# A change to a kernel

A Trainium2 kernel in raw Bass. Each change is traced through the code before it is run; then its result is given, and at the end why.

## The inputs

From the reference program:

~~~python
kernel_name = 'mk_prb_d2_jaxref_r4_2d0a06'
~~~

The reference program's inputs, by name, type and shape:

~~~text
L0_attn_seq_embeddings: float32 [8, 1024, 256]
L0_attn_in_proj_w: float32 [1024, 256]
L0_attn_conv_w: float32 [512, 1, 4]
L0_attn_conv_b: float32 [512]
L0_attn_x_proj_w: float32 [96, 512]
L0_attn_dt_proj_w: float32 [512, 64]
L0_attn_dt_proj_b: float32 [512]
L0_attn_A_log: float32 [512, 16]
L0_attn_D: float32 [512]
L0_attn_out_proj_w: float32 [256, 512]
L0_attn_ffn_w1: float32 [1024, 256]
L0_attn_ffn_b1: float32 [1024]
L0_attn_ffn_w2: float32 [256, 1024]
L0_attn_ffn_b2: float32 [256]
L0_ffn_scores: float32 [1024, 8]
L0_ffn_expert_weights: float32 [1024, 2]
L0_ffn_top_experts: int32 [1024, 2]
L0_ffn_w1: float32 [256, 2048]
L0_ffn_w2: float32 [2048, 256]
L1_attn_qkv_w: float32 [256, 768]
L1_attn_qkv_b: float32 [768]
L1_attn_w1_write: float32 [256, 64]
L1_attn_w2_write: float32 [256, 64]
L1_attn_w1_read: float32 [256, 64]
L1_attn_w2_read: float32 [256, 64]
L1_attn_memv_w: float32 [256, 256]
L1_attn_memv_b: float32 [256]
L1_attn_memg_w: float32 [256, 16]
L1_attn_memg_b: float32 [16]
L1_attn_mem_scale: float32 [16]
L1_attn_out_w: float32 [256, 256]
L1_attn_out_b: float32 [256]
L1_attn_J: float32 [6, 6]
L1_attn_decays: float32 [16]
L1_ffn_W1: float32 [1024, 256]
L1_ffn_b1: float32 [1024]
L1_ffn_W2: float32 [256, 1024]
L1_ffn_b2: float32 [256]
L1_ffn_scale: float32 []
~~~

## The kernel

This version passes the check below. Parts that the changes do not touch are left out, as marked.

~~~python
from contextlib import ExitStack
import concourse.bass as bass
from concourse import mybir
F32 = mybir.dt.float32
F32R = mybir.dt.float32r
BF16 = mybir.dt.bfloat16
ALU = mybir.AluOpType
ACT = mybir.ActivationFunctionType
AX_X = mybir.AxisListType.X
P = 128
B, S, D = 8, 1024, 256
NT = S // P
KD = D // P
HALF = 512
NC = S // HALF
TC = HALF // P
DI, NS, DTR, NCONV = 512, 16, 64, 4
MI = DI // P
FF = 1024
MF = FF // P
ME = 2048 // P
H, DH, NG = 16, 16, 8
VC = 2 * (DH + 1)
VW = 64
SLOTS = 3
VP = 32
VC1 = DH + 1
NPQ = 21
FCH = 3
FR = 7 * H
# ... lines 31 to 39 left out
    at, out = 0, {}
# ... lines 41 to 47 left out
def ring_plan(units, orders=None):
    plan, owner, turn = {}, {}, {"a": {}, "v": {}}
    for name, _, drainers in units if orders is None else ():
        for who in drainers:
# ... lines 52 to 54 left out
        for who, order in orders.items():
# ... lines 56 to 58 left out
    for n, (name, banks, drainers) in enumerate(units):
        need = {"a": 0, "v": 0}
        for bank in banks:
            for who, k in owner.get(bank, {}).items():
                need[who] = max(need[who], k)
        mine = {who: turn[who][name] for who in drainers}
        for bank in banks:
            owner[bank] = mine
        assert name not in plan
        plan[name] = (banks, n + 1, need, mine)
# ... lines 69 to 88 left out
MD = MI // ND
# ... lines 90 to 93 left out
DECAY_BANKS = (2, 3, 4, 5)
SIDE_BANKS = (6, 7)
MOE_BANKS = (2, 3, 4)
W_SLOTS = 6
# ... lines 98 to 141 left out
    at, out = 0.0, []
    for i in range(NH + 2):
        at = max(at, float(i * STEPS))
        for unit in side_units(i):
# ... lines 146 to 152 left out
def put(table, at, task, end=NH * STEPS):
# ... lines 154 to 209 left out
    for unit in prelude_units() + [u for u, _, _ in SIDE]:
# ... lines 211 to 217 left out
def max_chunks():
    return [(it, ch) for it in range(NT) for ch in range(it // TC + 1)]
def exp_chunks():
    return [(jt, ch) for ch in range(NC) for jt in range(TC * (ch + 1))]
def max_width(it, ch):
# ... lines 223 to 237 stand in the diff
        width = 2 * exp_width(jt, ch)
        if at + width > RING_COLS:
            at = 0
        need = max([n // 2 + 1 for n, (a, w, _) in enumerate(plan) if n >= len(plan) - 24 and a < at + width
                    and at < a + w], default=0)
        plan.append((at, width, need))
        at += width
    return plan
EXPS_AT = exps_plan()
# ... lines 247 to 421 stand in the diff
    ctx = ExitStack()
    with ctx:
        def sb(name, shape, dt=F32, where=ctx):
            return where.enter_context(nc.sbuf_tensor(name, shape, dt))
        def sem(name):
            return ctx.enter_context(nc.semaphore(name))
# ... lines 428 to 431 left out
        def place(at, *buffers):
# ... lines 433 to 460 left out
        xm1, delta1, du1, h0, _ = place(
            par1_at, ("xm1", [P, MI, HALF]), ("delta1", [P, MI, HALF]), ("du1", [P, MI, HALF]), ("h0", [P, MF, HALF]))
        yT, _ = place(raw_at, ("yT", [P, MI, HALF]))
        moe2, moe_h, _ = place(par1_at, ("moe2", [P, ME, D]), ("moe_h", [P, 3, HALF]))
        moe1, _ = place(par1_at + 3 * MI * HALF * 4, ("moe1", [P, KD, ME * P]))
        xm, delta, du, gate = (xm0, xm1), (delta0, delta1), (du0, du1), (gate0, gate1)
# ... lines 467 to 469 left out
        (w_l1, x_row, xn1, xT, ident_b, mask_b, ln1_stats, ln1_mv, ln1_rstd, l1_at) = place(
            arena_at, ("w_l1", [P, W_COLS - L0_COLS]), ("x_row", [P, NT, D]), ("xn1", [P, NT, D]),
            ("xT", [P, 2, KD, S + 1]), ("ident_b", [P, P], BF16), ("mask_b", [P, P], BF16),
            ("ln1_stats", [P, NT, 6]), ("ln1_mv", [P, NT, 2]), ("ln1_rstd", [P, NT]))
        assert arena_at + 4 * (W_COLS - L0_COLS) <= after_scan
        def weight(name, k=None):
            a, b = W_AT[name]
            v = w_l0[:, a:b] if b <= L0_COLS else w_l1[:, a - L0_COLS:b - L0_COLS]
# ... lines 478 to 492 stand in the diff
            ("feat_r", [P, TC, NPQ * H]), ("gsum", [FR, FCH, 1 + HALF]))
        linesT, jlines, _ = place(lines_at, ("linesT", [6 * H, HALF]), ("jlines", [P, TC, H, 6]))
        square, _ = place(lines_at, ("square", [P, TC, 2 * H, 6]))
        prod = xn1[0:FR, 0:FCH * HALF // D, :].rearrange("p a d -> p (a d)").rearrange("p (c n) -> p c n", c=FCH)
        g1, g2, h_at = place(body_at, ("g1", [P, KD, FF]), ("g2", [P, MF, D]))
        h1, _ = place(h_at, ("h1", [P, MF, HALF]))
        zT, _ = place(h_at, ("zT", [P, KD, S]))
        ps = ctx.enter_context(nc.psum_tensor("ps", [P, 8, 512], F32))
# ... lines 501 to 562 left out
        ring_filled = sem("ring_filled")
        drained_a = sem("drained_a")
        drained_v = sem("drained_v")
        xn_done = sem("xn_done")
# ... lines 567 to 572 stand in the diff
        outer_done = sem("outer_done")
        lines_read = sem("lines_read")
        lines_sq = sem("lines_sq")
        lines_sqrt = sem("lines_sqrt")
# ... lines 577 to 599 left out
        def claim(plan, unit):
            banks, _, need, _ = plan[unit]
# ... lines 602 to 606 left out
        def full(eng, plan, unit):
            banks, ready, _, _ = plan[unit]
            eng.wait_ge(ring_filled, ready)
            return ps[:, banks[0]:banks[-1] + 1, :].rearrange("p b n -> p (b n)")
        def drained(eng, plan, unit, who):
            eng.wait_ge(drained_a if who == "a" else drained_v, plan[unit][3][who])
# ... lines 613 to 632 left out
        def wide(ap, middle):
# ... lines 634 to 648 left out
        def _(sp):
# ... lines 650 to 696 left out
            sp.wait_ge(x_kept, 16 * B)
            end_round(sp, 1, leader=True)
            plan = L1_PLAN
            sp.wait_ge(setup1_p, 1)
            for task in SP_ORDER:
# ... lines 702 to 720 stand in the diff
                        for who in "av":
                            drained(sp, plan, ("qk", n // 4, i, NC - 1), who)
# ... lines 723 to 729 stand in the diff
                            j = 2 * (n % 4) + half
                            for r, part in enumerate(order):
                                src = hi if part == "h" else lo
                                row = 64 * half + DH * r
                                sp.dma_start(dst[row:row + DH, slot, :].bitcast(F32),
                                             src[DH * j:DH * (j + 1), :].bitcast(F32)).then_inc(signal[slot], 16)
                elif kind == "maxima":
                    for who in "av":
                        drained(sp, plan, ("mt", n), who)
                    for row, part in ((48, neg_hi), (49, neg_lo)):
                        sp.dma_start(qs[row:128:64, n % SLOTS, :].bitcast(F32).rearrange("h (i t) -> h i t", i=NT),
                                     part.bitcast(F32)).then_inc(neg_in[n % SLOTS], 16)
                elif kind == "resid":
                    if n:
                        sp.wait_ge(out_left, 16 * (NT // 2) * n)
                    sp.dma_start(x_row[:, :, :], resid[n + 1].rearrange("(t p) d -> p t d", p=P)).then_inc(resid_in, 16)
# ... lines 746 to 753 left out
        def _(pe):
            mm, tp = nc.tensor.matmul, nc.tensor.transpose
# ... lines 756 to 761 left out
            def side(unit):
                kind, j = unit[0], unit[1]
                bank = claim(L0_PLAN, unit)
                half = slice((j % NC) * HALF, (j % NC + 1) * HALF)
# ... lines 766 to 946 left out
            def dense(unit):
# ... lines 948 to 967 left out
                elif kind == "pb":
                    t, w = unit[2], weight("tb", KD)
                    for k in range(KD):
                        mm(bank[:, 0:D], xT[:, b % 2, k, tokens(t)], w[:, k, 0:D], start=(k == 0), stop=(k == KD - 1),
                           skip_group_check=True)
# ... lines 973 to 999 left out
                elif kind == "zt":
                    c, k = unit[2:]
                    pe.wait_ge(z_done, NG * (b + 1))
                    for tt in range(TC):
                        last = tp(bank[:, tt * P:(tt + 1) * P], z[:, b % 2, TC * c + tt, k * P:(k + 1) * P], ident)
                elif kind == "wo":
                    w = weight("out", KD)
                    drained(pe, plan, ("zt", b, 2 * unit[2] // TC, KD - 1), "a")
                    for j in range(2):
                        t = 2 * unit[2] + j
                        for k in range(KD):
                            last = mm(bank[:, j * D:(j + 1) * D], zT[:, k, t * P:(t + 1) * P], w[:, k, :],
# ... lines 1012 to 1026 stand in the diff
                    for k in range(KD):
                        last = mm(bank, g1[:, k, m * P:(m + 1) * P], xT[:, b % 2, k, tokens(TC * c, HALF)],
                                  start=(k == 0), stop=(k == KD - 1))
                elif kind == "o":
                    c, tt = unit[2:]
                    drained(pe, plan, ("e2", b, MF // 2 - 1), "v")
                    pe.wait_ge(gelu1_done, NC * b + c + 1)
                    for m in range(MF):
                        last = mm(bank[:, 0:D], h1[:, m, tt * P:(tt + 1) * P], g2[:, m, :], start=(m == 0),
                                  stop=(m == MF - 1))
                last.then_inc(ring_filled, 1)
            for unit in PE_ORDER:
                if unit[0] in ("sm", "mt", "st", "pv", "ot"):
                    attend(unit)
# ... lines 1041 to 1044 left out
        def _(act):
            def f(out_, in_, func, **kw):
                return nc.scalar.activation(out_, in_, func, **kw)
# ... lines 1048 to 1055 left out
            def norm_tile(b, t):
                act.wait_ge(scale_done, b + 1)
                act.wait_ge(offset_done, b + 1)
                f(x_row0[:, t, :], x_row0[:, t, :], ACT.Identity, scale=ln_rstd[:, t:t + 1],
                  bias=ln_shift[:, t:t + 1]).then_inc(norm_done, 1)
# ... lines 1061 to 1149 left out
            banks = len(DECAY_BANKS)
            for k in range(NH * STEPS):
# ... lines 1152 to 1163 left out
                f(state_bank(k), delta[j % 2][:, e * MD + d, :], ACT.Exp,
                  scale=neg_a[:, (e * MD + d) * NS + n:(e * MD + d) * NS + n + 1]).then_inc(decay_done, 1)
# ... lines 1166 to 1172 left out
            for task in ACT_ORDER:
                kind, n = task[0], task[1]
                if kind == "st":
                    both = full(act, plan, task).rearrange("p (i n) -> p i n", i=2)[:, :, 0:exp_width(*task[2:])]
                    at, width, used = EXPS_AT[EXP_AT[task[1:]]]
                    if used:
                        act.wait_ge(pt_read, used)
                    f(exps[:, at:at + width].rearrange("p (i n) -> p i n", i=2), both, ACT.Exp,
                      scale=float(DH) ** -0.5).then_inc(drained_a, 1)
                elif kind == "mt":
                    bank = full(act, plan, task)
                    if n:
                        act.wait_ge(neg_in[(n - 1) % SLOTS], 32 * ((n - 1) // SLOTS + 1))
                    f(neg_hi, bank[0:2 * NT, 0:P], ACT.Copy, scale=-1.0).then_inc(drained_a, 1)
                elif kind == "turn":
                    ch = task[2]
                    act.wait_ge(pt_read, UNITS // 2 * n + (TC // 2 if ch == 0 else UNITS // 2))
                    if n and ch == 0:
                        full(act, plan, ("ot", n - 1))
                    f(oT[:, ch * HALF:(ch + 1) * HALF], ps[:, PV_BANK, :], ACT.Copy).then_inc(oT_done, 1)
# ... lines 1193 to 1198 stand in the diff
                elif kind == "qk":
                    i, c = task[2:]
                    bank = full(act, plan, task)
                    for g in range(4 * n - SLOTS, 4 * n) if n and i + c == 0 else ():
                        act.wait_ge(q_in[g % SLOTS], loads(g, True))
                        act.wait_ge(k_in[g % SLOTS], loads(g, False))
                    col = 2 * i + n % 2
                    f((q_hi, k_hi)[i][:, c * HALF:(c + 1) * HALF], bank, ACT.Identity,
                      bias=param("qkb")[:, col:col + 1]).then_inc(drained_a, 1)
# ... lines 1208 to 1242 left out
        def _(dve):
# ... lines 1244 to 1371 left out
            scale, rate = param("scale"), param("decay")[0:FR, :]
            by_head = "p (h d) -> p h d"
            def attend(e):
                kind, g = e[0], e[1]
                h = 2 * (g % NG)
                if kind == "sm":
                    it, ch = e[2:]
# ... lines 1379 to 1399 left out
            for task in DVE_ORDER:
# ... lines 1401 to 1403 left out
                elif kind == "stats":
                    dve.wait_ge(x_loaded, 16 * (b + 1))
                    for t in (2 * task[2], 2 * task[2] + 1):
                        V.bn_stats(ln1_stats[:, t, :], xn1[:, t, :]).then_inc(stats_seen, 1)
                elif kind == "spread":
# ... lines 1409 to 1412 left out
                    V.tensor_scalar(ln1_rstd[:, :], ln1_mv[:, :, 1], EPS, None, ALU.add).then_inc(ln_var, 1)
                elif kind == "inverse":
                    dve.wait_ge(ln_sqrt, b + 1)
                    link("v", V.reciprocal(ln1_rstd[:, :], ln1_rstd[:, :]))
                elif kind == "normal":
# ... lines 1418 to 1423 stand in the diff
                    drained(dve, plan, task, "a")
                    V.scalar_tensor_tensor((q_lo, k_lo)[i][:, half], bank, param("qkb")[:, col:col + 1],
                                           (q_hi, k_hi)[i][:, half].bitcast(F32), ALU.add, ALU.subtract)\
                        .then_inc(drained_v, 1)
                elif kind == "pa":
# ... lines 1429 to 1432 left out
                    V.tensor_tensor(into[:, :, 0:DH], bank[:, 0:D].rearrange(by_head, h=H),
                                    param("vb").rearrange(by_head, h=H), ALU.add).then_inc(vals_done, 1)
                    V.tensor_tensor(gate_in[:, t, :], bank[:, 448:464], param("mgb"), ALU.add).then_inc(drained_v, 1)
# ... lines 1436 to 1464 left out
                elif kind == "fw":
# ... lines 1466 to 1470 left out
                        V.tensor_copy(gsum[:, ch, 0:1], gsum[:, ch, HALF:HALF + 1]).then_inc(gsum_set, 1)
                    dve.wait_ge(gsum_set, (b * NC + c) * FCH + ch + 1)
                    V.tensor_tensor_scan(gsum[:, ch, 1:], rate.broadcast_to([FR, HALF]), bank[0:FR, :],
                                         gsum[:, ch, 0:1], ALU.mult, ALU.add).then_inc(drained_v, 1)
                elif kind == "fr":
# ... lines 1476 to 1482 stand in the diff
                        .then_inc(drained_v, 1)
                elif kind == "ms":
                    tiles = slice(TC * task[2], TC * (task[2] + 1))
                    V.tensor_tensor(mem_in[:, tiles, :],
                                    full(dve, plan, task)[:, 0:TC * H].rearrange("p (t h) -> p t h", t=TC),
                                    wide(param("mscale"), TC), ALU.mult).then_inc(drained_v, 1)
                elif kind == "gate":
                    c = task[2]
                    tiles = slice(TC * c, TC * (c + 1))
                    dve.wait_ge(sig_done, NC * b + c + 1)
                    link("v", V.tensor_scalar(mem_in[:, tiles, :], mem_in[:, tiles, :], 1.0, None, ALU.add))
                    link("v", V.scalar_tensor_tensor(mem_in[:, tiles, :], gate_in[:, tiles, :], 1.0, mem_in[:, tiles, :],
                                                     ALU.add, ALU.mult))
                    link("v", V.reciprocal(mem_in[:, tiles, :], mem_in[:, tiles, :]))
                    link("v", V.tensor_reduce(gate8[:, tiles], mem_in[:, tiles, :], AX_X, ALU.add))
                    link("v", V.tensor_scalar(gate8[:, tiles], gate8[:, tiles], 1.0 / H, None, ALU.mult))
                    for t in range(TC * c, TC * (c + 1)):
                        last = V.tensor_scalar(z[:, b % 2, t, :], z[:, b % 2, t, :], gate8[:, t:t + 1], None, ALU.mult)
                    last.then_inc(gates_read, 1)
                elif kind == "e1":
                    k, c = task[2:]
                    half = slice(c * HALF, (c + 1) * HALF)
                    V.scalar_tensor_tensor(g1[:, k, half], full(dve, plan, task), scale, weight("g1", KD)[:, k, half],
                                           ALU.mult, ALU.add).then_inc(drained_v, 1)
                elif kind == "e2":
                    q = slice(2 * task[2], 2 * task[2] + 2)
                    V.scalar_tensor_tensor(g2[:, q, :], full(dve, plan, task).rearrange("p (k n) -> p k n", k=2), scale,
                                           weight("g2", MF)[:, q, :], ALU.mult, ALU.add).then_inc(drained_v, 1)
                elif kind == "bias":
                    dve.wait_ge(resid_in, 16 * (b + 1))
                    V.tensor_tensor(x_row[:, :, :], x_row[:, :, :], wide(param("outb"), NT), ALU.add).then_inc(biased, 1)
                elif kind == "o":
                    t = TC * task[2] + task[3]
                    bank = full(dve, plan, task)
                    dve.wait_ge(biased, b + 1)
                    V.tensor_tensor(x_row[:, t, :], bank[:, 0:D], x_row[:, t, :], ALU.add).then_inc(drained_v, 1)
                elif kind == "wo":
# ... lines 1520 to 1523 left out
                    V.tensor_tensor(both, bank.rearrange("p (t d) -> p t d", t=2), both, ALU.add).then_inc(drained_v, 1)
            end_round(dve, 2)
        @block.gpsimd
        def _(pool):
            G = nc.gpsimd
            def row_task(task):
                kind, j, i = task
                if kind == "du":
# ... lines 1532 to 1535 left out
                    pair = slice(i * MD, (i + 1) * MD)
# ... lines 1537 to 1573 left out
            for task in POOL_ORDER:
                kind, n = task[0], task[1]
                if kind == "select":
                    jt, ch = task[2:]
                    width = exp_width(jt, ch)
# ... lines 1579 to 1685 left out
    resid = nc.dram_tensor("resid", (B + 1, S, D), F32, kind="Internal").ap()
# ... lines 1687 to 1689 left out
~~~

## The check

Each version is built for the chip and then run in the instruction-level simulator with its race detector on. The run must end, and the outputs must be finite and agree with the reference within bounds. A version can fail by a data race, a semaphore race, a deadlock, NaN or inf, wrong values, a read of memory that it has not written, or a refusal by the build. The simulator fills memory that was never written with NaN and refuses most reads of bytes that still belong to an earlier tile.

## Change 1, to the kernel above

~~~diff
--- before.py
+++ after.py
@@ -223,15 +223,11 @@
     return min(HALF, (it + 1) * P - ch * HALF)
 def exp_width(jt, ch):
     return min(HALF, (ch + 1) * HALF - jt * P)
-MAX_LEAD = 16
-PV_LAG = 2
 UNITS = len(exp_chunks())
 ROW = NG * UNITS
 PAIRS = B * NG
 RING_COLS = 4 * S + HALF
 EXPS = [(g, jt, ch) for g in range(PAIRS) for jt, ch in exp_chunks()]
-PE_SHARE = 1.4
-TICK = 2.5
 def exps_plan():
     plan, at = [], 0
     for _, jt, ch in EXPS:
@@ -247,175 +243,215 @@
 EXP_AT = {e: n for n, e in enumerate(EXPS)}
 def last_exp(g):
     return ("st", g, NT - 1, NC - 1)
-def attention_times():
-    out = []
-    for g in range(PAIRS):
-        for k, (it, ch) in enumerate(max_chunks()):
-            out.append((g * UNITS + k - MAX_LEAD, ("sm", g, it, ch)))
-        out.append((g * UNITS + UNITS - 1 - MAX_LEAD + 2.25, ("mt", g)))
-        for k, (jt, ch) in enumerate(exp_chunks()):
-            u = g * UNITS + k
-            out.append((u + 0.5, ("st", g, jt, ch)))
-            if jt % 2:
-                out.append((u + PV_LAG + 0.75, ("pv", g, jt, ch)))
-        out.append((g * UNITS + UNITS - 1 + PV_LAG + 3.1, ("ot", g)))
-    return out
-def dense_units():
-    out = []
-    def add(name, cost, floor, *after):
-        out.append((name, cost, floor, after))
-    for b in range(B + 1):
-        first = b * ROW
-        if b:
-            for c in range(NC):
-                for k in range(KD):
-                    add(("zt", b - 1, c, k), 0.44, first + 8.0, *((("ms", b, NC - 1), 0),) if b < B else ())
-            for i in range(NT // 2):
-                add(("wo", b - 1, i), 1.72, first + 8.0, (("zt", b - 1, NC - 1, KD - 1), 0.9))
-        if b == B:
-            break
+WIDE_BANKS = ([4, 5], [6, 7])
+DENSE_BANKS = ([0], [1], [3])
+PV_BANK = 2
+SCORES = {P: 0.26, 2 * P: 0.32, 3 * P: 0.37, HALF: 0.43}
+LENGTH = {"xt": 0.55, "qk": 1.8, "pa": 1.6, "pb": 1.35, "lt": 0.5, "jw": 0.6, "fw": 0.5, "fr": 0.5, "ms": 2.2,
+          "zt": 0.55, "wo": 1.8, "e1": 0.35, "e2": 0.7, "f1": 1.85, "o": 3.55}
+EMPTY_A = {"xt": 0.61, "qk": 0.69, "pa": 0.55, "pb": 0.24, "lt": 0.6, "jw": 0.49, "zt": 0.6, "f1": 0.69, "mt": 0.27}
+EMPTY_V = {"qk": 0.75, "pa": 0.6, "pb": 0.43, "fw": 1.42, "fr": 0.75, "ms": 0.22, "e1": 0.75, "e2": 0.75, "o": 0.42,
+           "wo": 0.68, "mt": 0.28, "ot": 1.1}
+LEAD = 16
+LAG = 3
+SPANS = {"early": (-40, -26), "late": (-28, 4), "second": (12, 20), "mlp": (16, 90), "close": (8, 16)}
+def layer1_tasks():
+    tasks, before, place = {}, {}, {}
+    def add(engine, unit, length, tick, *after, late=0.06):
+        kind = (engine, unit[0])
+        tasks[(engine,) + unit] = (length, tick, [a for a in after + (before.get(kind),) if a], late)
+        before[kind] = (engine,) + unit
+    def spread(units, first, span):
+        total, at = sum(LENGTH[u[0]] for u in units), 0.0
+        for u in units:
+            place[u] = first + span[0] + (span[1] - span[0]) * at / total
+            at += LENGTH[u[0]]
+    def dense(unit, *after, a=(), v=()):
+        kind = unit[0]
+        add("p", unit, LENGTH[kind], place[unit], *after)
+        if kind in EMPTY_A:
+            add("a", unit, EMPTY_A[kind], place[unit], ("p",) + unit, *a)
+        if kind in EMPTY_V:
+            add("v", unit, EMPTY_V[kind], place[unit], (("a" if kind == "qk" else "p"),) + unit, *v)
+    def tiles(*kind):
+        return [kind + (c, k) for c in range(NC) for k in range(KD)]
+    def project(n):
         for i in range(2):
             for c in range(NC):
-                add(("qk", 2 * b + 1, i, c), 1.72, first + 13.5)
+                a = [("s", "stack", g) for g in range(max(0, 4 * n - SLOTS), 4 * n)] if i + c == 0 else []
+                dense(("qk", n, i, c), ("a", "xt", n // 2, c, KD - 1), a=a)
+        for g in range(4 * n, 4 * n + 4):
+            add("s", ("stack", g), 8.8, g * UNITS - LEAD - 8, ("v", "qk", n, 1, NC - 1),
+                ("p",) + last_exp(g - SLOTS) if g >= SLOTS else None, late=2.6)
+    def pair(g):
+        b, first = g // NG, g * UNITS
+        for n, (it, ch) in enumerate(max_chunks()):
+            unit, width = ("sm", g, it, ch), max_width(it, ch)
+            add("p", unit, SCORES[width] + (0.2 if it // TC == ch else 0), first + n - LEAD,
+                ("s", "stack", g) if n == 0 else None)
+            add("v", unit, 0.18 + width / 492, first + n - LEAD, ("p",) + unit)
+        place["mt", g] = first + UNITS - LEAD
+        add("p", ("mt", g), 0.27, place["mt", g], ("v", "sm", g, NT - 1, NC - 1))
+        add("a", ("mt", g), EMPTY_A["mt"], place["mt", g], ("p", "mt", g), ("s", "maxima", g - 1) if g else None)
+        add("v", ("mt", g), EMPTY_V["mt"], place["mt", g], ("a", "mt", g))
+        add("s", ("maxima", g), 1.2, place["mt", g], ("v", "mt", g), late=2.0)
+        for n, (jt, ch) in enumerate(exp_chunks()):
+            unit, width, tick, lag = ("st", g, jt, ch), exp_width(jt, ch), first + n, first + n + LAG
+            used = EXPS_AT[EXP_AT[unit[1:]]][2]
+            add("p", unit, SCORES[width], tick, ("s", "maxima", g))
+            add("a", unit, 0.17 + width / 602, tick, ("p",) + unit, ("p", "pv") + EXPS[2 * used - 1] if used else None)
+            last = ("a",) + unit
+            if jt // TC == ch:
+                last = ("g", "select") + unit[1:]
+                add("g", ("select",) + unit[1:], 0.41, tick, ("a",) + unit)
+            if jt % 2:
+                turned = ("a", "turn") + ((g, 0) if ch else (g - 1, NC - 1))
+                add("p", ("pv",) + unit[1:], 0.08 + (exp_width(jt - 1, ch) + width) / 1180, lag, ("a",) + unit, last,
+                    ("v", "pa", b, jt), turned if jt == 1 and g + ch else None)
+            if jt == TC * (ch + 1) - 1:
+                add("a", ("turn", g, ch), 0.6, lag, ("p", "pv") + unit[1:], ("p", "ot", g - 1) if g and not ch else None)
+        add("p", ("ot", g), 0.9, first + UNITS + LAG, ("a", "turn", g, NC - 1))
+        add("v", ("ot", g), EMPTY_V["ot"], first + UNITS + LAG, ("p", "ot", g), ("g", "join", g - 1) if g else None)
+        add("g", ("join", g), 1.35, first + UNITS + LAG, ("v", "ot", g), ("v", "gate", b, NC - 1))
+    for b in range(B):
+        first = b * ROW
+        spread(tiles("xt", b) + [("qk", 2 * b, i, c) for i in range(2) for c in range(NC)], first, SPANS["early"])
+        spread([u for c in range(NC) for u in
+                [(kind, b, t) for t in range(TC * c, TC * (c + 1)) for kind in ("pa", "pb")] + [("lt", b, c), ("jw", b, c)]
+                + [(kind, b, c, ch) for ch in range(FCH) for kind in ("fw", "fr")] + [("ms", b, c)]],
+               first, SPANS["late"])
+        spread([("qk", 2 * b + 1, i, c) for i in range(2) for c in range(NC)], first, SPANS["second"])
+        spread([("e1", b, k, c) for k in range(KD) for c in range(NC)] + [("e2", b, q) for q in range(MF // 2)]
+               + [u for c in range(NC) for u in [("f1", b, c, m) for m in range(MF)] + [("o", b, c, t) for t in range(TC)]],
+               first, SPANS["mlp"])
+        spread(tiles("zt", b) + [("wo", b, i) for i in range(NT // 2)], first + ROW, SPANS["close"])
+    for b in range(B):
+        start = place["xt", b, 0, 0]
+        add("s", ("fetch", b), 0.6, start - 20, ("p", "ms", b - 1, NC - 1) if b else None, late=6.0)
+        for i in range(NT // 2):
+            add("v", ("stats", b, i), 0.9, start - 18, ("s", "fetch", b))
+        add("v", ("spread", b), 1.5, start - 14, ("v", "stats", b, NT // 2 - 1))
+        add("a", ("deviation", b), 2.8, start - 13, ("v", "spread", b))
+        add("v", ("inverse", b), 0.25, start - 12, ("a", "deviation", b))
+        for i in range(NT // 2):
+            add("v", ("normal", b, i), 0.9, start - 11, ("v", "inverse", b))
+        add("a", ("split", b), 0.33, start - 10, ("v", "normal", b, 0), ("s", "rows", b - 1, 1) if b else None)
+        add("v", ("split", b), 0.33, start - 9, ("a", "split", b))
+        for i in range(2):
+            add("s", ("rows", b, i), 3.8, start - 8, ("v", "split", b), ("p", "e2", b - 1, MF // 2 - 1) if b else None,
+                late=3.0)
+        for c, k in [u[2:] for u in tiles("xt", b)]:
+            dense(("xt", b, c, k), ("v", "normal", b, 2 * c + 1), ("p", "f1", b - 2, NC - 1, MF - 1) if b > 1 else None)
+        project(2 * b)
+        project(2 * b + 1)
+        for c in range(NC):
+            for t in range(TC * c, TC * (c + 1)):
+                n = NT * b + t
+                dense(("pa", b, t), ("a", "xt", b, NC - 1, KD - 1), ("p", "o", b - 1, NC - 1, TC - 1) if b else None,
+                      ("v", "gate", b - 1, NC - 1) if b else None, ("p", "zt", b - 2, NC - 1, KD - 1) if b > 1 else None,
+                      a=[("g", "outer", (n - TC) // NT, (n - TC) % NT)] if n >= TC else [])
+                dense(("pb", b, t), ("p", "pa", b, t))
+                add("g", ("outer", b, t), 1.1, place["pb", b, t], ("a", "pb", b, t),
+                    ("v", "lines", (n - 2) // NT, (n - 2) % NT) if n >= 2 else None)
+                add("v", ("lines", b, t), 1.1, place["pb", b, t], ("g", "outer", b, t))
+            at, n = place["lt", b, c], NC * b + c - 1
+            add("v", ("square", b, c), 1.92, at, ("v", "lines", b, TC * c + TC - 1),
+                ("g", "feat_w", n // NC, n % NC) if n >= 0 else None)
+            add("a", ("length", b, c), 2.9, at, ("v", "square", b, c))
+            add("v", ("unit", b, c), 2.65, at, ("a", "length", b, c))
+            dense(("lt", b, c), ("v", "unit", b, c))
+            dense(("jw", b, c), ("a", "lt", b, c))
+            free = ("p", "fr", b, c - 1, FCH - 1) if c else None
+            add("g", ("feat_r", b, c), 4.4, at, ("v", "unit", b, c), free)
+            add("g", ("feat_w", b, c), 4.4, at, ("a", "jw", b, c), free)
+            for ch in range(FCH):
+                dense(("fw", b, c, ch), ("g", "feat_w", b, c))
+                dense(("fr", b, c, ch), ("g", "feat_r", b, c), ("p", "fw", b, c, ch),
+                      v=[("v", "fw", b, c, ch), ("v", "split", b)] + ([("p", "ms", b, c - 1)] if c else []))
+            dense(("ms", b, c), ("v", "fr", b, c, FCH - 1))
+            add("a", ("logistic", b, c), 0.5, place["ms", b, c], ("v", "ms", b, c))
+            add("v", ("gate", b, c), 2.9, place["ms", b, c], ("a", "logistic", b, c), ("v", "pb", b, TC * c + TC - 1))
         for k in range(KD):
             for c in range(NC):
-                add(("e1", b, k, c), 0.86, first + 14.0, (("ms", b, NC - 1), 2.5))
-        for m in range(MF):
-            add(("f1", b, 0, m), 1.72, first + 16.0, (("e1", b, KD - 1, NC - 1), 0.9))
+                dense(("e1", b, k, c), ("s", "rows", b, 1), ("p", "ms", b, NC - 1))
         for q in range(MF // 2):
-            add(("e2", b, q), 0.86, first + 16.0, (("e1", b, KD - 1, NC - 1), 0))
+            dense(("e2", b, q), ("s", "rows", b, 1), ("p", "ms", b, NC - 1))
+        at = place["e1", b, 0, 0]
+        add("s", ("resid", b), 0.6, at - 10, ("s", "store", b - 1, NT // 2 - 1) if b else None, late=5.0)
+        add("v", ("bias", b), 2.3, at, ("s", "resid", b))
         for c in range(NC):
-            if c:
-                for m in range(MF):
-                    add(("f1", b, c, m), 1.72, first + 16.0, (("o", b, c - 1, TC - 1), 0))
-            for tt in range(TC):
-                add(("o", b, c, tt), 3.44, first + 16.0, (("f1", b, c, MF - 1), 3.6), (("e2", b, MF // 2 - 1), 0.9))
-    return [unit for b in range(B) for unit in before_row(b)] + out
-def before_row(b):
-    first, out = b * ROW, []
-    for c in range(NC):
-        for k in range(KD):
-            out.append((("xt", b, c, k), 0.44, first - 36.0, ()))
-    for i in range(2):
-        for c in range(NC):
-            out.append((("qk", 2 * b, i, c), 1.72, first - 31.0, ((("xt", b, c, KD - 1), 0.8),)))
-    for c in range(NC):
-        last = ("pb", b, TC * (c + 1) - 1)
-        out.append((("lt", b, c), 0.44, first - 30.0, ((last, 3.6),)))
-        out.append((("jw", b, c), 0.5, first - 30.0, ((("lt", b, c), 0.8),)))
-        for ch in range(FCH):
-            out.append((("fw", b, c, ch), 0.3, first - 30.0, ((("jw", b, c), 3.8),)))
-            out.append((("fr", b, c, ch), 0.3, first - 30.0, ((("jw", b, c), 3.8),)))
-        out.append((("ms", b, c), 2.7, first - 30.0, ((("fr", b, c, FCH - 1), 1.6),)))
-    for c in range(NC):
-        for t in range(TC * c, TC * (c + 1)):
-            after = ((("xt", b, NC - 1, KD - 1), 0.8),) + (((("o", b - 1, NC - 1, TC - 1), 0),) if b else ())
-            out.append((("pa", b, t), 1.56, first - 28.0, after))
-            out.append((("pb", b, t), 1.08, first - 28.0, after))
+            for m in range(MF):
+                dense(("f1", b, c, m), ("v", "e1", b, KD - 1, NC - 1), ("p", "o", b, 0, TC - 1) if c else
+                      ("p", "wo", b - 1, NT // 2 - 1) if b else None)
+            add("a", ("gelu", b, c), 6.2, place["o", b, c, 0] - 1, ("a", "f1", b, c, MF - 1))
+            for t in range(TC):
+                dense(("o", b, c, t), ("a", "gelu", b, c), ("v", "e2", b, MF // 2 - 1), v=[("v", "bias", b)])
+        for c, k in [u[2:] for u in tiles("zt", b)]:
+            dense(("zt", b, c, k), ("g", "join", NG * b + NG - 1), ("p", "o", b, NC - 1, TC - 1),
+                  ("p", "ms", b + 1, NC - 1) if b + 1 < B else None)
+        for i in range(NT // 2):
+            dense(("wo", b, i), ("a", "zt", b, i // 2, KD - 1), v=[("v", "o", b, i // 2, i % 2 * 2 + 1)])
+            add("s", ("store", b, i), 0.6, place["wo", b, i], ("v", "wo", b, i), late=3.0)
+    for g in range(PAIRS):
+        pair(g)
+    return tasks
+def layer1_orders():
+    tasks = layer1_tasks()
+    pools = {"wide": [[0.0, banks] for banks in WIDE_BANKS], "dense": [[0.0, banks] for banks in DENSE_BANKS]}
+    missing, followers, ready, empties, needs = {}, {name: [] for name in tasks}, {}, {}, {}
+    for name in tasks:
+        if name[0] == "p" and name[1] != "pv":
+            empties[name[1:]] = [who for who in "av" if (who,) + name[1:] in tasks]
+            mine = [name] + [(who,) + name[1:] for who in "av"]
+            needs[name] = {a for who in empties[name[1:]] for a in tasks[(who,) + name[1:]][2] if a not in mine}
+            needs[name] -= set(tasks[name][2])
+    for name, (_, _, after, _) in tasks.items():
+        all_of = set(after) | needs.get(name, set())
+        missing[name], ready[name] = len(all_of), 0.0
+        for a in all_of:
+            followers[a].append(name)
+    open_tasks = {e: {n for n in tasks if n[0] == e and not missing[n]} for e in "pavgs"}
+    free, orders, banks, held = {e: 0.0 for e in "pavgs"}, {e: [] for e in "pavgs"}, {}, {}
+    for _ in tasks:
+        best = None
+        for e in "pavgs":
+            for name in open_tasks[e]:
+                start = max(ready[name], free[e])
+                if name in needs:
+                    start = max(start, min(at for at, _ in pools["wide" if name[1] in ("sm", "st", "ot") else "dense"]))
+                choice = (start, tasks[name][1], name)
+                if best is None or choice[:2] < best[:2]:
+                    best = choice
+        start, _, name = best
+        length, _, _, late = tasks[name]
+        end, e, unit = start + length, name[0], name[1:]
+        open_tasks[e].discard(name)
+        free[e] = end
+        orders[e].append(unit)
+        if name in needs:
+            held[unit] = min(pools["wide" if unit[0] in ("sm", "st", "ot") else "dense"], key=lambda pool: pool[0])
+            held[unit][0] = float("inf")
+            banks[unit] = held[unit][1]
+        elif e in "av" and unit in held:
+            empties[unit].remove(e)
+            if not empties[unit]:
+                held.pop(unit)[0] = end + 0.06
+        for one in followers[name]:
+            felt = end + (late if one[0] != e or e == "s" else 0.0)
+            ready[one] = max(ready[one], felt - (tasks[one][0] if name in needs.get(one, ()) else 0.0))
+            missing[one] -= 1
+            if not missing[one]:
+                open_tasks[one[0]].add(one)
+    return orders, banks, max(free.values())
+L1_ORDERS, L1_BANKS, L1_END = layer1_orders()
+PE_ORDER, ACT_ORDER, DVE_ORDER, POOL_ORDER, SP_ORDER = [L1_ORDERS[e] for e in "pavgs"]
+def layer1_units():
+    out = []
+    for unit in PE_ORDER:
+        if unit in L1_BANKS:
+            out.append((unit, L1_BANKS[unit], "".join(who for who, order in (("a", ACT_SET), ("v", DVE_SET)) if unit in order)))
     return out
-def dense_times():
-    left, done, now = dense_units(), {}, -40.0
-    while left:
-        best, soonest = None, None
-        for unit in left:
-            name, cost, floor, after = unit
-            if any(one not in done for one, _ in after):
-                continue
-            ready = max([floor] + [done[one][1] + lag for one, lag in after])
-            if ready <= now:
-                best = unit
-                break
-            if soonest is None or ready < soonest:
-                soonest = ready
-        if best is None:
-            now = soonest
-            continue
-        left.remove(best)
-        done[best[0]] = (now, now + best[1] / TICK)
-        now += best[1] / PE_SHARE
-    return done
-DENSE = dense_times()
-DENSE_DRAINS = {"xt": "a", "qk": "av", "pa": "av", "pb": "av", "lt": "a", "jw": "a", "fw": "v", "fr": "v", "ms": "v",
-                "zt": "a", "wo": "v", "e1": "v", "e2": "v", "f1": "a", "o": "v"}
-def ends(*name):
-    return DENSE[name][1]
-def engine_orders():
-    pe, act, dve, pool, sp = [], [], [], [], []
-    for at, unit in attention_times():
-        kind = unit[0]
-        pe.append((at, unit))
-        if kind == "sm":
-            dve.append((at + 0.35, unit))
-        elif kind == "mt":
-            act.append((at + 0.3, unit))
-            dve.append((at + 0.6, unit))
-            sp.append((at + 0.9, ("maxima", unit[1])))
-        elif kind == "st":
-            act.append((at + 0.35, unit))
-            if unit[2] // TC == unit[3]:
-                pool.append((at + 0.8, ("select",) + unit[1:]))
-        elif kind == "pv":
-            if unit[2] == TC * (unit[3] + 1) - 1:
-                act.append((at + 0.9, ("turn", unit[1], unit[3])))
-        elif kind == "ot":
-            dve.append((at + 0.4, unit))
-            pool.append((max(at + 1.2, ends("ms", unit[1] // NG, NC - 1) + 2.4), ("join", unit[1])))
-    for g in range(PAIRS):
-        sp.append((g * UNITS - 23.0, ("stack", g)))
-    for unit, (at, end) in DENSE.items():
-        pe.append((at, unit))
-        who = DENSE_DRAINS[unit[0]]
-        if "a" in who:
-            act.append((end + 0.3, unit))
-        if "v" in who:
-            dve.append((end + (0.8 if "a" in who else 0.4), unit))
-    for b in range(B):
-        first = b * ROW
-        sp.append((first - 62.0, ("fetch", b)))
-        for i in range(NT // 2):
-            dve.append((first - 53.0 + i, ("stats", b, i)))
-            dve.append((first - 47.0 + i, ("normal", b, i)))
-        dve.append((first - 49.0, ("spread", b)))
-        act.append((first - 48.6, ("deviation", b)))
-        dve.append((first - 48.2, ("inverse", b)))
-        sp.append((first - 42.0, ("rows", b)))
-        for t in range(NT):
-            end = ends("pb", b, t)
-            pool.append((end + 0.8, ("outer", b, t)))
-            dve.append((end + 1.5, ("lines", b, t)))
-        for c in range(NC):
-            end = ends("pb", b, TC * (c + 1) - 1)
-            dve.append((end + 1.7, ("square", b, c)))
-            act.append((end + 2.1, ("length", b, c)))
-            dve.append((end + 2.5, ("unit", b, c)))
-            pool.append((end + 3.2, ("feat_r", b, c)))
-            pool.append((ends("jw", b, c) + 0.8, ("feat_w", b, c)))
-            end = ends("ms", b, c)
-            act.append((end + 0.8, ("logistic", b, c)))
-            dve.append((end + 1.2, ("gate", b, c)))
-            act.append((ends("f1", b, c, MF - 1) + 0.7, ("gelu", b, c)))
-        for i in range(NT // 2):
-            sp.append((ends("wo", b, i) + 1.0, ("store", b, i)))
-        loaded = ends("wo", b - 1, NT // 2 - 1) + 1.5 if b else -12.0
-        sp.append((loaded, ("resid", b)))
-        dve.append((loaded + 3.0, ("bias", b)))
-        assert loaded + 3.0 < ends("o", b, 0, 0)
-    return [[unit for _, unit in sorted(one, key=lambda x: x[0])] for one in (pe, act, dve, pool, sp)]
-PE_ORDER, ACT_ORDER, DVE_ORDER, POOL_ORDER, SP_ORDER = engine_orders()
-WIDE_BANKS = [[4, 5], [6, 7]]
-DENSE_BANKS = (0, 1, 3)
-PV_BANK = 2
-def layer1_units():
-    who = {"sm": "v", "st": "a", "ot": "v", "mt": "av"}
-    out, wide, dense = [], 0, 0
-    for unit in PE_ORDER:
-        if unit[0] in ("sm", "st", "ot"):
-            out.append((unit, WIDE_BANKS[wide % len(WIDE_BANKS)], who[unit[0]]))
-            wide += 1
-        elif unit[0] != "pv":
-            out.append((unit, [DENSE_BANKS[dense % len(DENSE_BANKS)]], who.get(unit[0]) or DENSE_DRAINS[unit[0]]))
-            dense += 1
-    return out
+ACT_SET, DVE_SET = set(ACT_ORDER), set(DVE_ORDER)
 L0_PLAN = ring_plan(layer0_units())
 L1_PLAN = ring_plan(layer1_units(), {"a": ACT_ORDER, "v": DVE_ORDER})
 def build(nc, x_in, w_in, p_in, moe1_in, moe2_in, resid, out):
@@ -478,15 +514,14 @@
             return v if k is None else v.rearrange("p (k n) -> p k n", k=k)
         (vals, z, rows, rden, total, smax, smax2, gate_in, mem_in, gate8, qs, ks, q_hi, q_lo, k_hi, k_lo, exps, oT,
          body_at) = place(
-            l1_at, ("vals", [P, 2, NT * H * VC1 + VP - VC1]), ("z", [P, 2, NT, D]), ("rows", [P, S + 2 * D], F32R),
+            l1_at, ("vals", [P, 2, NT * H * VC1 + VP - VC1]), ("z", [P, 2, NT, D]), ("rows", [P, 5, D], F32R),
             ("rden", [P, NT, 2]), ("total", [P, NT, 2, VC1]), ("smax", [P, H, NT]),
             ("smax2", [P, 2, NT - TC, NC]), ("gate_in", [P, NT, H]), ("mem_in", [P, NT, H]), ("gate8", [P, NT]),
             ("qs", [P, SLOTS, S], F32R), ("ks", [P, SLOTS, S], F32R), ("q_hi", [P, S], F32R), ("q_lo", [P, S], F32R),
             ("k_hi", [P, S], F32R), ("k_lo", [P, S], F32R), ("exps", [P, RING_COLS]), ("oT", [P, S]))
-        even, odd, odd_hi = (rows[0:8, 0:S].bitcast(F32), rows[0:8, S:S + D].bitcast(F32),
-                             rows[0:8, S + D:].bitcast(F32))
-        neg_hi, neg_lo = rows[32:32 + 2 * NT, 0:P], rows[32:32 + 2 * NT, P:2 * P]
-        zero_rows = rows[64:66, 0:S]
+        split_hi, split_lo = rows[0:2 * NT + 2, 0, :], rows[96:98 + 2 * NT, 0, :]
+        neg_hi, neg_lo = rows[32:32 + 2 * NT, 0, 0:P], rows[32:32 + 2 * NT, 0, P:]
+        zero_rows = rows[80:82, 0, :]
         pt1, pt2, outer, lines, norm, feat_w, feat_r, gsum, lines_at = place(
             body_at, ("pt1", [P, TC, 2 * 4 * H]), ("pt2", [P, TC, 2 * 4 * H]), ("outer", [P, 2, 2 * H, 4, 4]),
             ("lines", [P, 2, TC, 2 * H, 6]), ("norm", [P, TC * 2 * H]), ("feat_w", [P, TC, NPQ * H]),
@@ -567,6 +602,7 @@
         ln_var = sem("ln_var")
         ln_sqrt = sem("ln_sqrt")
         resid_in = sem("resid_in")
+        split_done = sem("split_done")
         h_read = sem("h_read")
         acc_read = sem("acc_read")
         rows_in = sem("rows_in")
@@ -702,19 +738,21 @@
                 kind, n = task[0], task[1]
                 if kind == "fetch":
                     if n:
-                        sp.wait_ge(rows_in, 160 * n)
+                        sp.wait_ge(split_done, 2 * n)
                         full(sp, plan, ("ms", n - 1, NC - 1))
                     sp.dma_start(xn1[:, :, :], resid[n + 1].rearrange("(t p) d -> p t d", p=P)).then_inc(x_loaded, 16)
                 elif kind == "rows":
-                    sp.wait_ge(xn_done, NT * n + 1)
+                    sp.wait_ge(split_done, 2 * (n + 1))
                     if n:
                         full(sp, plan, ("e2", n - 1, MF // 2 - 1))
                         full(sp, plan, ("e1", n - 1, KD - 1, NC - 1))
-                    for r in range(8):
-                        sp.dma_start(even[r:r + 1, (r % 4) * D:(r % 4 + 1) * D], xn1[1 + 2 * r:2 + 2 * r, 0, :])\
+                    i = task[2]
+                    for r, part in enumerate((split_hi, split_lo, split_hi)):
+                        sp.dma_start(rows[r:128:32, 1 + i, :].bitcast(F32), part[1 + 8 * i:9 + 8 * i:2, :].bitcast(F32))\
                           .then_inc(rows_in, 16)
-                    sp.dma_start(odd, xn1[2:18:2, 0, :]).then_inc(rows_in, 16)
-                    sp.dma_start(odd_hi[4:8, :], xn1[10:18:2, 0, :]).then_inc(rows_in, 16)
+                    for r, part in enumerate((split_hi, split_hi, split_lo)):
+                        sp.dma_start(rows[r:128:32, 3 + i, :].bitcast(F32), part[2 + 8 * i:10 + 8 * i:2, :].bitcast(F32))\
+                          .then_inc(rows_in, 16)
                 elif kind == "stack":
                     slot = n % SLOTS
                     for i in range(2):
@@ -723,7 +761,8 @@
                     if n >= SLOTS:
                         full(sp, plan, last_exp(n - SLOTS))
                         for row in (48, 112):
-                            sp.dma_start(qs[row:row + 2, slot, :].bitcast(F32), zero_rows.bitcast(F32))\
+                            sp.dma_start(qs[row:row + 2, slot, :].bitcast(F32).rearrange("p (i d) -> p i d", d=D),
+                                         zero_rows.bitcast(F32).unsqueeze(1).broadcast_to([2, S // D, D]))\
                               .then_inc(q_in[slot], 16)
                     for half in range(2):
                         for hi, lo, dst, signal, order in ((q_hi, q_lo, qs, q_in, "hhl"), (k_hi, k_lo, ks, k_in, "hlh")):
@@ -1012,15 +1051,18 @@
                                       start=(j == 0 and k == 0), stop=(j == 1 and k == KD - 1), skip_group_check=True)
                 elif kind == "e1":
                     k, c = unit[2:]
-                    pe.wait_ge(rows_in, 160 * (b + 1))
-                    last = mm(bank, odd[0:4, k * P:(k + 1) * P], even[0:4, c * HALF:(c + 1) * HALF],
-                              start=True, stop=True)
+                    pe.wait_ge(rows_in, 192 * (b + 1))
+                    for r in range(2):
+                        part = slice(32 * (2 * c + r), 32 * (2 * c + r) + 3)
+                        last = mm(bank[:, r * D:(r + 1) * D], rows[part, 3, k * P:(k + 1) * P], rows[part, 1, :],
+                                  start=True, stop=True, skip_group_check=True)
                 elif kind == "e2":
                     q = unit[2]
-                    by_c = even.rearrange("e (r i c) -> e c r i", r=4, c=4)
                     for j in range(2):
-                        last = mm(bank[:, j * D:(j + 1) * D].rearrange("p (r i) -> p r i", r=4),
-                                  odd_hi[:, j * P:(j + 1) * P], by_c[:, q], start=True, stop=True)
+                        for r in range(4):
+                            part, at = slice(32 * r, 32 * r + 3), j * D + r * D // 4
+                            last = mm(bank[:, at:at + D // 4], rows[part, 4, j * P:(j + 1) * P], rows[part, 2, q::4],
+                                      start=True, stop=True, skip_group_check=True)
                 elif kind == "f1":
                     c, m = unit[2:]
                     drained(pe, plan, ("e1", b, KD - 1, NC - 1), "v")
@@ -1193,6 +1235,11 @@
                 elif kind == "deviation":
                     act.wait_ge(ln_var, n + 1)
                     f(ln1_rstd[:, :], ln1_rstd[:, :], ACT.Sqrt).then_inc(ln_sqrt, 1)
+                elif kind == "split":
+                    act.wait_ge(xn_done, NT * n + 1)
+                    if n:
+                        act.wait_ge(rows_in, 192 * n)
+                    f(split_hi, xn1[0:2 * NT + 2, 0, :], ACT.Copy).then_inc(split_done, 1)
                 elif kind == "xt":
                     c, k = task[2:]
                     f(xT[:, n % 2, k, tokens(TC * c, HALF)], full(act, plan, task), ACT.Copy).then_inc(drained_a, 1)
@@ -1418,6 +1465,10 @@
                     for t in (2 * task[2], 2 * task[2] + 1):
                         V.tensor_scalar(xn1[:, t, :], xn1[:, t, :], ln1_mv[:, t, 0:1], ln1_rstd[:, t:t + 1],
                                         ALU.subtract, ALU.mult).then_inc(xn_done, 1)
+                elif kind == "split":
+                    dve.wait_ge(split_done, 2 * b + 1)
+                    V.scalar_tensor_tensor(split_lo, xn1[0:2 * NT + 2, 0, :], 1.0, split_hi.bitcast(F32), ALU.mult,
+                                           ALU.subtract).then_inc(split_done, 1)
                 elif kind == "qk":
                     i, c = task[2:]
                     bank, half, col = full(dve, plan, task), slice(c * HALF, (c + 1) * HALF), 2 * i + b % 2
@@ -1476,7 +1527,6 @@
                     c, ch = task[2:]
                     bank = full(dve, plan, task)
                     drained(dve, plan, ("fw", b, c, ch), "v")
-                    dve.wait_ge(rows_in, 160 * (b + 1))
                     if c:
                         full(dve, plan, ("ms", b, c - 1))
                     V.scalar_tensor_tensor(prod[:, ch, :], gsum[:, ch, 0:HALF], rate, bank[0:FR, :], ALU.mult, ALU.mult)\
~~~

### Trace

1. The diff, hunk by hunk.
 - Scheduling constants and the tick tables go. `layer1_tasks` and `layer1_orders` now simulate the engines with a list scheduler and return the orders and `L1_BANKS`. Banks stay wide [4,5]/[6,7], dense 0, 1, 3 and PV 2.
 - `rows` becomes [P,5,D] F32R, with `split_hi`, `split_lo`, `neg_hi`, `neg_lo` and `zero_rows` in slot 0.
 - A semaphore `split_done` is added.
 - SP `fetch` and `rows` wait on `split_done`, and `rows` issues small DMAs into slots 1 to 4.
 - The zero fill of `qs` becomes a broadcast.
 - PE `e1` and `e2` use K=3 F32R matmuls at partitions 0, 32, 64 and 96.
 - ACT and DVE gain a `split` task.
 - DVE `fr` loses its `rows_in` wait.

2. Space: the old `rows` is 1024+512 = 1536 elements per partition, the new one 1280. It shrinks by 1024 bytes, so nothing that follows moves up.

3. Overlap in slot 0: `split_hi` is partitions 0..17, `neg_hi` and `neg_lo` are 32..47 (columns 0..127 and 128..255), `zero_rows` is 80..81, and `split_lo` is 96..113. All are disjoint, and the DMAs write only slots 1..4.

4. Who writes `zero_rows`? The setup lines are left out. They cannot name `even` or `odd_hi` if the file still builds, yet the old code needed zeros in several parts of `rows`. Whether the clear starts at partition 80 or covers the whole tensor is unseen. The Trainium skill states no general rule on a Pool or Vector start partition. This stays a small open risk.

5. Zero fill shape: `qs[row:row+2, slot, :]` as (i d) with d=256 is [2,4,256]. The source unsqueezed and broadcast to [2, S // D, D] is [2,4,256]. A DMA source may repeat.

6. `split` on ACT, b=0: it waits `xn_done` ≥ 1, the increment of tile t=0, and reads only tile 0. For b=1 it waits for 9, again t=0, and `rows_in` ≥ 192. DMA count: i=0,1 with 3+3 each is 12, times 16 is 192. PE waits 192*(b+1), which agrees. At b=7 the wait is 1536 = 8*192.

7. `split` on DVE waits `2*b+1` and increments to 2b+2. Can ACT's next increment satisfy that wait? ACT for b+1 waits `rows_in` 192(b+1), whose DMAs wait `split_done` 2(b+1), so DVE must come first. The values are unambiguous. The overwrite of `split_lo` is ordered behind ACT's `rows_in` wait through `split_done`. Both tensor inputs start in partition 0, and the output starts at 96, a quadrant start.

8. Removed wait in `fr`: it held `prod` (in `xn1`) behind DMA reads of `xn1`. Those DMAs now read `split_hi` and `split_lo`. In their place `xn1` is read by ACT `split`, which DVE `split` waits for, and by DVE `split` itself. Does DVE `split` come before `fr` in the order? The list `v=[("v", "fw", b, c, ch), ("v", "split", b)]` says yes. A wait on the drained `fw`, itself a later DVE instruction, also stands before the write. `fetch` waits `split_done` ≥ 2n and the full `ms`, so its write of `xn1` follows both splits.

9. `rows` against the matmuls of the previous row: `full(sp, plan, ("e2", n - 1, ...))` and the same for `e1` precede the DMAs. The model lists only `e2` for this task. Could `e1` be later in PE order, so that SP blocks? `e1` and `e2` have the same predecessors and banks and tie on start, and `e1` has the lower tick, so it is picked first. Even otherwise `f1` and `o` need `e1`, long before the next row.

10. Values of `e1`: slot 1 holds token 1,3,5,7 rows at partitions 32j+r in the order hi, lo, hi. Slot 3 holds 2,4,6,8 as hi, hi, lo. The K=3 product is hi·hi + lo·hi + hi·lo. For c=1, r=1 the part is 96..98, rank row 3, written to columns 256..511, as in the old block-diagonal form (columns 768..1023). Good to nearly fp32.

11. Values of `e2`: slots 2 and 4 hold tokens 9..15 and 10..16. `rows[part, 2, q::4]` has 64 elements. The old `by_c[:, q]` gave i*4+q within rank r at column r*64+i; the new `at` is j*256 + r*64. Equal. The last slice, r=3 and j=1, ends at 512.

12. Accumulate flags: each matmul uses `start=True` and `stop=True` on disjoint columns. Clearing bits does not touch data, and nothing accumulates later.

13. Row tiles: `e1` writes one bank from partitions 0 and 32 (64 and 96 for c=1) back to back, and `e2` from four row groups. The PSUM page of the Trainium skill reports that two TensorE writes from different row tiles of one tiling mode into one bank and quadrant collide on silicon. Nothing but queue order separates them here. The check is a simulator with a race detector. Whether it models concurrency inside the one PE queue cannot be read from the code. This is the riskiest access of the change.

14. Deadlock by order: the scheduler takes a task only when its predecessors are already scheduled, and a bank user only when its emptiers' needs are scheduled too, so modelled waits cannot cycle. Some of the printed waits follow.
 - ACT `st` waits `pt_read` ≥ `used`. The model has `EXPS[2 * used - 1]`, the odd chunk of the used-th `pv` (12 chunks per pair, even).
 - `turn` waits `ot` of g-1, which is modelled.
 - ACT `mt` waits `neg_in` of n-1, modelled as `maxima` g-1.
 - ACT `qk` waits for stacks 4n-3..4n-1, modelled.
 - `stack` g waits `last_exp(g - SLOTS)`, modelled.
 - `resid` waits all the stores, modelled.
 - DVE `fr` waits `ms` c-1, modelled.
 Waits in the left-out branches cannot be matched.

15. Bank bookkeeping: `ring_plan` walks `PE_ORDER` with `L1_BANKS` and takes drain ranks from the new orders. `ACT_SET` and `DVE_SET` are defined before `layer1_units()` is called. `qk` and `mt` get "av", `st` "a", `sm` "v". A bank is freed in the model only after its last emptier, so claims are satisfiable.

16. Shared buffers under the new order.
 - `h1` and `zT` overlap: `f1` c=0 follows `wo` b-1, and `zt` follows the last `o`.
 - `g1` and the feature buffers overlap: `e1` follows the last `ms`, and `pa` follows the last `o` of b-1.
 - `gsum`: DVE `fw` of c=1 must follow `fr` of c=0. No such edge is written, but `fr` is ready at least one 4.4 µs `feat_w` earlier and has the lower tick, so it goes first.
 - `xT[b % 2]`: `xt` b follows the last `f1` of b-2.

17. Weighing: the new semaphore counts, shapes and algebra agree, and the modelled edges cover every printed wait. The riskiest new access is the pair of row-tile matmuls into one bank; only PE queue order stands behind it in the simulator. Next come the unseen clear of `zero_rows` and hidden waits. The most likely course is that the version runs to the end with right values. The leading alternative is a reported bank conflict.

Verdict before the run: it passes the check (chance of passing: 66 in 100).

### Result

The version failed with a data race.

~~~text
PsumBankConflict: PSUM bank conflict (core 0): PE WRITE(ps) and the earlier PE WRITE(ps) both use PSUM bank 0, partitions 0-31, and nothing orders them: the earlier instruction is PE instruction #6907 and engine PE is only synchronized with PE instructions through #6884. PSUM collision: two Tensor Engine matmuls from different row tiles (stationary operands at SBUF partitions 0 and 32, tiling mode 32x128) write the same PSUM bank quadrant (partitions 0-127 and 0-127) without ordering. The PE array runs different row tiles of one tiling mode concurrently; on trn2 this is NRT error 1004 (PSUM_COLLISION) at 4 or more fp32 columns per matmul and silently wrong sums at 1-2 columns.
Prior Instruction I-13509 :  PE Matmult wait:S[rows_in]>=192 out=[dt.float32@ps_set:[[4096, 128], [1, 256]]] in=[dt.float32r@rows_96_set+256:[[1280, 3], [1, 256]], dt.float32r@rows_96_set+768:[[1280, 3], [1, 128]]] start_tensor_calc=True stop_tensor_calc=True tile_size=(32, 128) tile_position=(0, 0) 
Current Instruction I-13510 :  PE Matmult out=[dt.float32@ps_set+256:[[4096, 128], [1, 256]]] in=[dt.float32r@rows_96_set+41216:[[1280, 3], [1, 256]], dt.float32r@rows_96_set+41728:[[1280, 3], [1, 128]]] start_tensor_calc=True stop_tensor_calc=True tile_size=(32, 128) tile_position=(32, 0)  update:S[ring_filled]++1
~~~

## Trying a fix

Step 13 found it. I-13509 and I-13510 are the `e1` matmuls of `r = 0` and `r = 1`, at tile positions (0, 0) and (32, 0), both in bank 0. PE must wait for each row tile's completion; `e2` needs this between its four tiles as well.

~~~diff
--- before.py
+++ after.py
@@ -604,4 +604,5 @@
         resid_in = sem("resid_in")
         split_done = sem("split_done")
+        row_tile_done = sem("row_tile_done")
         h_read = sem("h_read")
         acc_read = sem("acc_read")
@@ -984,4 +985,9 @@
                         last = tp(both[:, t * P:(t + 1) * P], oT[:, t * P:(t + 1) * P], ident)
                     last.then_inc(ring_filled, 1)
+            row_tile_steps = []
+            def row_tile_step(matmul):
+                row_tile_steps.append(matmul)
+                matmul.then_inc(row_tile_done, 1)
+                pe.wait_ge(row_tile_done, len(row_tile_steps))
             def dense(unit):
                 kind, b = unit[0], unit[1]
@@ -1054,4 +1060,6 @@
                     pe.wait_ge(rows_in, 192 * (b + 1))
                     for r in range(2):
+                        if r:
+                            row_tile_step(last)
                         part = slice(32 * (2 * c + r), 32 * (2 * c + r) + 3)
                         last = mm(bank[:, r * D:(r + 1) * D], rows[part, 3, k * P:(k + 1) * P], rows[part, 1, :],
@@ -1059,6 +1067,8 @@
                 elif kind == "e2":
                     q = unit[2]
-                    for j in range(2):
-                        for r in range(4):
+                    for r in range(4):
+                        if r:
+                            row_tile_step(last)
+                        for j in range(2):
                             part, at = slice(32 * r, 32 * r + 3), j * D + r * D // 4
                             last = mm(bank[:, at:at + D // 4], rows[part, 4, j * P:(j + 1) * P], rows[part, 2, q::4],
~~~

Each wait counts the increment of the last matmul of the previous row tile, so two row tiles never meet in a bank. `e2` keeps its columns; with `r` outside, both `j` share one tile. The counter reaches 8 * (4 + 4 * 3) = 128, and only PE raises it, after each earlier wait. One more semaphore is used. Faults in later rows, hidden by this early stop, are the main risk. Chance of passing: 73 in 100.

The patched version passed the check.

The run confirms that the waits on `row_tile_done` clear the reported conflict, and no later fault showed; the patched version was not run on a chip. The patch cures the fault and gives up the overlap of row tiles within each `e1` and `e2` unit, as PE stalls between them. No run tested the `e2` hunk alone, and no message named it. No other printed place calls for the same mend. The try says that PE must wait, but the wait is one way to meet the rule: row tiles that write different banks need no wait between them.

## Why change 1 failed

The deciding rule is in the Trainium skill's PSUM page: row tiles of one tiling mode run concurrently and may not write one bank and quadrant unordered, even in disjoint columns. Before the change the operands of `e1` and `e2` all started at partition 0, so one row tile served each bank.

A chip would meet the fault: the page measured error 1004 at 4 or more fp32 columns, and these matmuls have 256 and 64.

The trace in hindsight. Step 13 found the place and then let it go. It stated that "Nothing but queue order separates them here", then set that aside because the checker's concurrency model "cannot be read from the code". The check's failure list does not name a PSUM bank conflict, but it fails any data race. With every condition of the rule met in `part` and `bank[:, r * D:(r + 1) * D]`, two matmuls of one unit with no wait between them, the fault was certain on every schedule and should have decided the verdict. Step 17 ranked it first, as the "riskiest new access", yet forecast a pass, although no line closed it.

Step 12 is true about flags, but disjoint columns answer only the accumulation question.

Step 9 is wrong that `e1` and `e2` "have the same predecessors": in the model, through `needs`, each `e1` also follows the DVE drain of the `e1` before it, and each `e2` that of the `e2` before it, so the tie does not settle the order of the last units; the patched run met no deadlock there. Step 17 also overstates that "the modelled edges cover every printed wait": the SP task `rows` waits for `e1` of the previous row, and, as step 9 had noted, the model lists only `e2` for it.

To carry over. When a matmul is split into small-K matmuls at stationary partitions 0, 32, 64 or 96, check that different row tiles of one tiling mode never write one PSUM bank and quadrant without a wait for completion or an explicit drain between them; disjoint columns and PE queue order do not suffice.
